# A change to a kernel

A Trainium2 kernel in Tile. Each change is traced through the code before it is run; then its result is given, and at the end why.

## The inputs

From the reference program:

~~~python
kernel_name = 'mk_conv_attn_hybrid_d4_conv_nchw96_3f3673'
~~~

The reference program's inputs, by name, type and shape:

~~~text
x: float32 [4, 96, 64, 64]
L0_conv_Win: float32 [192, 96]
L0_conv_conv_w: float32 [192, 1, 3, 3]
L0_conv_conv_b: float32 [192]
L0_conv_sel_w: float32 [4, 38, 192]
L0_conv_dt_w: float32 [4, 192, 6]
L0_conv_dt_b: float32 [4, 192]
L0_conv_A_logs: float32 [768, 16]
L0_conv_Ds: float32 [768]
L0_conv_ln_g: float32 [192]
L0_conv_ln_b: float32 [192]
L0_conv_Wout: float32 [96, 192]
L1_conv_w1: float32 [576, 96]
L1_conv_g1: float32 [576]
L1_conv_b1: float32 [576]
L1_conv_m1: float32 [576]
L1_conv_v1: float32 [576]
L1_conv_wd: float32 [576, 1, 3, 3]
L1_conv_gd: float32 [576]
L1_conv_bd: float32 [576]
L1_conv_md: float32 [576]
L1_conv_vd: float32 [576]
L1_conv_w2: float32 [96, 576]
L1_conv_g2: float32 [96]
L1_conv_b2: float32 [96]
L1_conv_m2: float32 [96]
L1_conv_v2: float32 [96]
L2_attn_w1: float32 [192, 96]
L2_attn_bn1_gamma: float32 [192]
L2_attn_bn1_beta: float32 [192]
L2_attn_bn1_mean: float32 [192]
L2_attn_bn1_var: float32 [192]
L2_attn_r: float32 [192, 192]
L2_attn_i: float32 [192, 192]
L2_attn_rb: float32 [192]
L2_attn_ib: float32 [192]
L2_attn_w2: float32 [96, 192]
L2_attn_bn2_gamma: float32 [96]
L2_attn_bn2_beta: float32 [96]
L2_attn_bn2_mean: float32 [96]
L2_attn_bn2_var: float32 [96]
L2_ffn_W1: float32 [384, 96]
L2_ffn_b1: float32 [384]
L2_ffn_W2: float32 [96, 384]
L2_ffn_b2: float32 [96]
L3_attn_Wqkv: float32 [96, 288]
L3_attn_bqkv: float32 [288]
L3_attn_Wff: float32 [96, 96]
L3_attn_bff: float32 [96]
L3_ffn_W1: float32 [384, 96]
L3_ffn_b1: float32 [384]
L3_ffn_W2: float32 [96, 384]
L3_ffn_b2: float32 [96]
~~~

## The kernel

This version passes the check below. Parts that the changes do not touch are left out, as marked.

~~~python
from contextlib import ExitStack
import numpy as np
import concourse.bass as bass
import concourse.tile as tile
from concourse import mybir
from concourse._compat import with_exitstack
F32 = mybir.dt.float32
F16 = mybir.dt.float16
F8 = mybir.dt.float8e5
AF = mybir.ActivationFunctionType
ALU = mybir.AluOpType
AX = mybir.AxisListType
PSUM = bass.MemoryType.PSUM
B, C, H, W = 4, 96, 64, 64
L = H * W
K, NS, R, DI = 4, 16, 6, 192
NE = R + 2 * NS
HID, NT1 = 576, 5
FF = 4 * C
CH = 512
NCH = L // CH
# ... lines 22 to 32 stand in the diff
COLS = [
    ("convb_a", 1), ("convb_b", 1), ("ds_a", 4), ("ds_b", 4), ("one", 1),
    ("lng_a", 1), ("lng_b", 1), ("lnb_a", 1), ("lnb_b", 1),
    ("gd", 5), ("bd", 5), ("md", 5), ("vd", 5),
    ("g2", 1), ("b2", 1), ("m2", 1), ("v2", 1),
    ("bn2_g", 1), ("bn2_b", 1), ("bn2_m", 1), ("bn2_v", 1),
    ("f2_b1", 3), ("f2_b2", 1), ("f3_b1", 3), ("f3_b2", 1), ("bff", 1),
]
PREP = [("alog", 96), ("wd", 6 * NG)]
ROWS = [
    ("convw", 9 * DI), ("g1", HID), ("b1", HID), ("m1", HID), ("v1", HID), ("g2", C), ("v2", C),
    ("bn1_g", DI), ("bn1_b", DI), ("bn1_m", DI), ("bn1_v", DI), ("bn2_g", C), ("bn2_v", C),
# ... lines 45 to 51 stand in the diff
    at, out = 0, {}
    for name, n in fields:
        out[name] = slice(at, at + n)
        at += n
    return out, at
COL, NCOL = _offsets(COLS)
PRE, NPRE = _offsets(PREP)
ROW, NROW = _offsets(ROWS)
CS, NCS = _offsets(CST)
@with_exitstack
def hybrid_kernel(ctx: ExitStack, tc: tile.TileContext, a: dict):
    nc = tc.nc
    mm = nc.tensor.matmul
    act = nc.scalar.activation
    load = nc.sync.dma_start
    store = nc.sync.dma_start
    pool = lambda name, bufs=1, **kw: ctx.enter_context(tc.tile_pool(name=name, bufs=bufs, **kw))
    small = pool("small")
# ... lines 70 to 84 stand in the diff
    cols = small.tile([128, NCOL], F32, name="cols")
    cst = small.tile([128, NCS], F32, name="cst")
    def const(name, rows=slice(0, 128)):
        return cst[rows, CS[name]]
    def col(name, i=0, rows=slice(0, 128)):
        at = COL[name].start + i
        return cols[rows, at : at + 1]
    def load_row(out, name):
        load(out, a["rows"][:, ROW[name]].partition_broadcast(out.shape[0]))
        return out
    def rsqrt(out, var):
        act(out, var, AF.Ln, bias=eps[: out.shape[0]])
        act(out, out, AF.Exp, scale=-0.5)
# ... lines 98 to 102 left out
    sp = pool("scan", bufs=2)
    bp = pool("beside", bufs=2)
    xp = small.tile([128, H + 2, W + 2], F32, name="xp")
    nc.gpsimd.memset(xp, 0.0)
    nc.gpsimd.memset(xp[C : C + 1], 1.0)
    xn = xp[:, 1 : H + 1, 1 : W + 1]
    def xn_rows(c, rows=128):
# ... lines 110 to 121 stand in the diff
        for i in range(sets):
            t = dram1.tile(shape, F32, name=f"{name}{i}")
            if zero is not None:
# ... lines 125 to 141 stand in the diff
        return t.rearrange("p (a b) -> p a b", a=RPC)
    def view(t, o, c):
# ... lines 144 to 149 stand in the diff
    aneg = small.tile([128, 96], F32, name="aneg")
    ds_a = small.tile([128, 1], F32, name="ds_a")
    ds_b = small.tile([64, 1], F32, name="ds_b")
    w1 = small.tile([128, HID], F32, name="w1")
    w2 = small.tile([128, NT1 + 1, C], F32, name="w2")
    wkv = small.tile([128, 2 * C], F32, name="wkv")
    wq = small.tile([C, C + 1], F32, name="wq")
    wff = small.tile([C, C], F32, name="wff")
    wa1 = small.tile([128, DI], F32, name="wa1")
    wa2 = small.tile([128, 2, C], F32, name="wa2")
    wout_bias = small.tile([C, 1], F32, name="wout_bias")
    wc_a = small.tile([128, C], F32, name="wc_a")
    wc_b = small.tile([128, C], F32, name="wc_b")
    rdid = small.tile([128, DI], F32, name="rdid")
    rib = small.tile([128, DI], F32, name="rib")
    m2 = small.tile([128, C], F32, name="m2")
    sd, td = (small.tile([128, NT1], F32, name=n) for n in ("sd", "td"))
    t2, ta2 = (small.tile([C, 1], F32, name=n) for n in ("t2", "ta2"))
    diags = dram1.tile([128, 6 * NG, 32], F32, name="diags")
    ffn = [(small.tile([128, FF], F8, name=f"w1q{n}"), small.tile([128, 3, C], F8, name=f"w2q{n}"),
            small.tile([128, 4], F32, name=f"bq{n}")) for n in range(2)]
    def side_by_side(*stages):
        stages = list(stages)
        while stages:
            for s in list(stages):
                did = next(s, None)
                if did is None:
# ... lines 177 to 179 left out
    def scratch(t):
        at = 0
        def take(parts, *shape):
            nonlocal at
            n = int(np.prod(shape))
            at += n
            out = t[:parts, at - n : at]
            return out if len(shape) == 1 else out.rearrange("p (a b) -> p a b", b=shape[1])
        return take
    def first_weights():
        take = scratch(big("weights"))
        win = take(128, DI)
        load(win, a["win_t"])
# ... lines 193 to 199 stand in the diff
        act(aneg, pre[:, PRE["alog"]], AF.Exp)
        nc.vector.tensor_scalar(aneg, aneg, -1.0, None, ALU.mult)
        nc.vector.reduce_sum(ds_a, cols[:, COL["ds_a"]], axis=AX.X)
        nc.vector.reduce_sum(ds_b, cols[:64, COL["ds_b"]], axis=AX.X)
    def later_weights():
        for t, n in ((w1, "w1_t"), (w2, "w2_t"), (wkv, "wkv"), (wq, "wq_t"), (wff, "wff"), (wa2, "wa2_t")):
            load(t, a[n])
        take = scratch(big("weights"))
        wo_a, wo_b = take(128, C), take(64, C)
        load(wo_a, a["wout_t"][0:128])
        load(wo_b, a["wout_t"][128:DI])
        p = bank()
        mm(p[:C, 0:1], lhsT=wo_a, rhs=col("lnb_a"), start=True, stop=False)
        mm(p[:C, 0:1], lhsT=wo_b, rhs=col("lnb_b", rows=slice(0, 64)), start=False, stop=True)
        nc.vector.tensor_copy(wout_bias, p[:C, 0:1])
        nc.vector.tensor_scalar(wo_a, wo_a, col("lng_a"), None, ALU.mult)
        nc.vector.tensor_scalar(wo_b, wo_b, col("lng_b", rows=slice(0, 64)), None, ALU.mult)
        for wc, lo in ((wc_a, 0), (wc_b, 128)):
            p = bank()
            mm(p[:, :C], lhsT=const("cen_a")[:, lo : lo + 128], rhs=wo_a, start=True, stop=False)
# ... lines 220 to 237 left out
        for part in range(3):
            n = 2 * NG
            dg = take(128, n, 32)
            at = PRE["wd"].start + n * part
# ... lines 242 to 263 left out
        for at in (0, 1):
            load(rib[64 * at : 64 * at + 1], a["rib"][at : at + 1])
            nc.vector.tensor_scalar(rib[64 * at : 64 * at + 1], rib[64 * at : 64 * at + 1], 64.0, None, ALU.mult)
        yield 3.0
        for n, (wq1, wq2, bq) in zip(("f2", "f3"), ffn):
            w1f, w2f = take(128, FF), take(128, 3, C)
            b8 = bp.tile([128, 4], F8, name="b8", bufs=1)
            load(w1f, a[f"{n}_w1_t"])
            load(w2f, a[f"{n}_w2_t"])
            nc.vector.tensor_copy(wq1, w1f, saturate=False)
            nc.vector.tensor_copy(wq2, w2f, saturate=False)
            at = COL[f"{n}_b1"].start
            nc.vector.tensor_copy(b8, cols[:, at : at + 4], saturate=False)
            nc.vector.tensor_copy(bq, b8)
            yield 2.0
        nc.vector.memset(m2, 0.0)
    def group_norm(b):
        def chunks():
            for c in range(NCH):
                t = tmp("x")[:C]
                load(t, a["x"][b][:, chunk(c)])
                yield c, t
# ... lines 286 to 293 stand in the diff
            nc.vector.bn_stats(st[:, c, :], t)
# ... lines 295 to 302 stand in the diff
        nc.vector.tensor_copy(gm[:, 0:1], p[:C, 0:1])
        nc.vector.tensor_sub(gm[:, 1:2], mv[:, 0:1], gm[:, 0:1])
        nc.vector.scalar_tensor_tensor(gm[:, 1:2], gm[:, 1:2], gm[:, 1:2], mv[:, 1:2], ALU.mult, ALU.add)
        p = bank()
        mm(p[:C, 0:1], lhsT=grp, rhs=gm[:, 1:2], start=True, stop=True)
        rsqrt(gm[:, 2:3], p[:C, 0:1])
        nc.vector.scalar_tensor_tensor(gm[:, 3:4], gm[:, 0:1], -1.0, gm[:, 2:3], ALU.mult, ALU.mult)
        for c, t in again:
            act(xp[:C, 1 + c * RPC : 1 + (c + 1) * RPC, 1 : W + 1], split(t),
                AF.Identity, scale=gm[:, 2:3], bias=gm[:, 3:4])
            yield 1.2
    def input_conv(u, c):
        ua, ub = u
        pa, pb = (bank(), bank()), bank()
        for t in range(9):
            dy, dx = divmod(t, 3)
            rhs = [xp[:, e * RPC + dy : e * RPC + dy + RPC, dx : dx + W] for e in (c, c + 1)]
# ... lines 320 to 324 left out
        for e in (0, 1):
            cs = chunk(c + e)
            act(ua[:, cs], pa[e], AF.Identity, bias=col("convb_a"))
            for dup in (0, 64):
                act(ub[dup : dup + 64, cs], pb[64 * e : 64 * e + 64], AF.Identity,
                    bias=col("convb_b", rows=slice(64 * e, 64 * e + 64)))
        with tc.high_priority():
            cs = slice(c * CH, (c + 2) * CH)
            act(ua[:, cs], ua[:, cs], AF.Silu)
            last = act(ub[:, cs], ub[:, cs], AF.Silu)
            with tc.issue_after(last.ins):
                nc.scalar.preload_act_table_set("natural_log_exp_and_others")
    def scan_inputs(b, u, o, c):
# ... lines 338 to 340 left out
        mm(p, lhsT=sel[:, o, 0, :], rhs=view(ua, o, c), start=True, stop=False)
        mm(p, lhsT=sel[:, o, 1, :], rhs=view(ub, o, c), start=False, stop=True)
        xd = tmp("xd")
        act(xd, p, AF.Identity, bias=col("one"))
# ... lines 345 to 347 left out
        for part in range(3):
            p = bank()
            if part < 2:
                mm(p, lhsT=dtw[:, o + 2 * part, 0:128], rhs=xd, start=True, stop=True)
                at = [(slice(0, 128), o + 2 * part, slice(0, 128))]
            else:
                for e in (0, 1):
                    mm(p[64 * e : 64 * e + 64], lhsT=dtw[:, o + 2 * e, 128:DI], rhs=xd, start=True, stop=True)
                at = [(slice(64 * e, 64 * e + 64), o + 2 * e, slice(128, DI)) for e in (0, 1)]
            z = tmp("z")
            act(z, p, AF.Abs)
            act(z, z, AF.Exp, scale=-1.0)
            act(z, z, AF.Ln, bias=1.0)
            yield 1.2
            nc.vector.scalar_tensor_tensor(p, p, 0.0, z, ALU.max, ALU.add)
            g = tmp("g")
            nc.vector.tensor_mul(split(g), split(p), view(ub if part == 2 else ua, o, c))
            nc.scalar.copy(z, p)
            yield 1.2
            for rows, k, ch in at:
                store(d_delta[k][i][c][ch], z[rows])
                store(d_du[k][i][c][ch], g[rows])
    def skip_term(b, u, c):
        for t, lo, d in ((u[0], 0, ds_a), (u[1], 128, ds_b)):
# ... lines 372 to 405 stand in the diff
        before = None
        for at, (k, n, c) in enumerate(steps):
            scanned[b] = at
            nxt = fresh(at + 1) if at + 1 < len(steps) else None
            if nxt is not None:
                if need is not None:
                    need(at + 1)
                load_states(nxt, 0)
# ... lines 414 to 452 stand in the diff
                                beside.pop(0)
# ... lines 454 to 470 stand in the diff
    def turn(b):
# ... lines 472 to 504 stand in the diff
            mm(p, lhsT=const("cen_a")[:, lo : lo + 128], rhs=y[0], start=True, stop=False)
            mm(p, lhsT=const("cen_b")[:, lo : lo + 128], rhs=y[1], start=False, stop=True)
            s = tmp("sq")
            act(s, p, AF.Square)
            q.append(s)
            yield 2.0
        v = bank()
        mm(v[:C], lhsT=const("mean_a"), rhs=q[0], start=True, stop=False)
        mm(v[:C], lhsT=const("mean_b"), rhs=q[1], start=False, stop=True)
        r = tmp("r")
        rsqrt(r[:C], v[:C])
        po = bank()
# ... lines 517 to 530 stand in the diff
            nc.vector.memset(ring[:, :, :, edge : edge + 1], 0.0)
        quads = [list(range(q, min(q + 4, NG))) for q in range(0, NG, 4)]
        slot = 0
        def hidden(xin, g):
            nonlocal slot
            p = bank()
            for r in range(4):
                mm(p[32 * r : 32 * r + 32], lhsT=w1[:, 32 * g : 32 * g + 32], rhs=xin[:, r : r + 15 : 2, 1 : W + 1],
                   start=True, stop=True)
            h = ring[:, slot % 11]
            slot += 1
# ... lines 542 to 548 stand in the diff
            yield 3.6
            for q, groups in enumerate(quads):
                coming = list(quads[q + 1]) if q + 1 < len(quads) else []
                here, ready = ready, []
                for out in ((0, 1) if len(groups) == 4 else (0,)):
                    where = [(i, out) for i in range(4)] if len(groups) == 4 else [(i, o) for o in (0, 1) for i in (0, 1)]
                    for _ in range(2):
                        if coming:
                            ready.append(hidden(xin, coming.pop(0)))
                    p = bank()
                    for dx in range(3):
                        for n, (i, o) in enumerate(where):
                            mm(p[32 * n : 32 * n + 32], lhsT=wd[:, groups[i], o, dx, :], rhs=here[i][:, :, dx : dx + W],
                               start=dx == 0, stop=dx == 2)
                    h = tmp("h2")
                    act(h, p, AF.Relu, bias=td[:, q : q + 1], scale=sd[:, q : q + 1])
                    h2.append(h)
                    yield 4.4
            o = [tmp("o"), tmp("o")]
            for out in (0, 1):
                po = bank()
                for q in range(NQ):
                    mm(po[:C], lhsT=w2[:, q, :], rhs=h2[2 * q + out], start=q == 0, stop=False)
                mm(po[:C], lhsT=w2[:, NQ + out, :], rhs=h2[2 * NQ], start=False, stop=True)
                yield 4.4
                for half in (0, 1):
                    nc.vector.scalar_tensor_tensor(
                        o[half].rearrange("p (r o w) -> p r o w", o=2, w=W)[:C, :, out, :],
                        split(po[:C])[:, 4 * half : 4 * half + 4, :], t2,
                        xin[:C, 8 * half + 1 + out : 8 * half + 8 + out : 2, 1 : W + 1], ALU.add, ALU.add,
                    )
            for half in (0, 1):
                store(d_x2[im][:C, chunk(2 * c + half)], o[half][:C])
                yield from layer_norm(o[half][:C], xn_rows(2 * c + half, C), C)
        def outputs(first, last):
            for c in range(first, last - 1, -1):
                yield from scan_output(b, c)
        yield from outputs(7, 5)
        for c in (3, 2, 1, 0):
            yield from side_by_side(rows(c), outputs(2 * c - 2, max(2 * c - 3, 0)) if c > 0 else iter(()))
    def layer_norm(x, out, rows=128):
        p = bank()
        mm(p, lhsT=const("cen", slice(0, x.shape[0])), rhs=x, start=True, stop=True)
        r = tmp("r")
        act(r, p, AF.Square)
        yield 1.2
        v = bank()
        mm(v, lhsT=const("mean"), rhs=r, start=True, stop=True)
        rsqrt(r, v)
        yield 1.2
        if out.dtype == F8:
            nc.vector.tensor_tensor(out, r, p, ALU.mult, saturate=False)
        else:
            nc.vector.tensor_mul(out, split(r[:rows]), split(p[:rows]))
# ... lines 603 to 609 stand in the diff
            mm(p, lhsT=wq1[:, m * 128 : (m + 1) * 128], rhs=xq, start=True, stop=True)
# ... lines 611 to 617 stand in the diff
            mm(p[:C], lhsT=wq2[:, m, :], rhs=hq[:, m, :], start=m == 0, stop=m == 2)
# ... lines 619 to 629 stand in the diff
        tok = xn.rearrange("p a b -> p b a")
        for hh in range(2):
            hs = slice(hh * C, (hh + 1) * C)
            d = big("d").rearrange("p (h n) -> p h n", h=C)
            for g in range(16):
                p = bank()
                for e in range(4):
                    for s in (0, 64):
                        mm(p[s : s + 64, e * C : (e + 1) * C], lhsT=tok[:, g * 4 + e, :], rhs=wa1[:, hs],
                           start=True, stop=True)
                yield 1.5
                nc.vector.scalar_tensor_tensor(
                    d[:, :, g * 4 : g * 4 + 4].rearrange("p h n -> p n h"),
                    p[:, : 4 * C].rearrange("p (n h) -> p n h", n=4), 0.0,
                    rdid[:, hs].unsqueeze(1).to_broadcast([128, 4, C]), ALU.max, ALU.mult,
                )
                if g == 0:
                    for at in (0, 64):
                        one = d[at : at + 1, :, 0]
                        nc.vector.tensor_add(one, one, rib[at : at + 1, hs])
# ... lines 650 to 660 left out
            for g in range(16):
# ... lines 662 to 667 left out
                act(f[:, :, g * 4 : g * 4 + 4].rearrange("p h k -> p k h"),
                    p[:, : 4 * C].rearrange("p (k h) -> p k h", k=4), AF.Relu)
            v = big("v").rearrange("p (n h) -> p n h", n=64)
            for g in range(C // 8):
                p = bank()
                for e in range(8):
                    for s in (0, 64):
                        mm(p[s : s + 64, e * 64 : (e + 1) * 64], lhsT=f[:, g * 8 + e, :],
                           rhs=const("r2")[:, s : s + 64], start=True, stop=True)
                yield 2.0
                nc.scalar.copy(v[:, :, g * 8 : g * 8 + 8].rearrange("p n h -> p h n"),
                               p.rearrange("p (h n) -> p h n", h=8))
            yf = big("y")[:, :L]
            y = yf.rearrange("p (a b) -> p a b", a=64)
            load(yf[C:], a["zeros"][: 128 - C])
            for g in range(8):
                tab = tmp("tab").rearrange("p (a b) -> p a b", a=8)
                load(tab, a["gtab"][:, g * 8 : g * 8 + 8, :])
                p = bank()
                for e in range(8):
                    mm(p[:C, e * 64 : (e + 1) * 64], lhsT=v[:, g * 8 + e, :], rhs=tab[:, e, :], start=True, stop=True)
# ... lines 689 to 725 stand in the diff
                nc.vector.tensor_add(vk, vk, pg[:C, :C])
        yield from spectral(b, layer_2_ffn_and_keys)
        nc.vector.tensor_mul(vk, vk, const("mask", slice(0, C)))
        p = bank()
        mm(p[:C, :C], lhsT=vk, rhs=wff, start=True, stop=True)
        m1 = bp.tile([C, C], F32, name="m1", bufs=1)
        nc.vector.tensor_copy(m1, p[:C, :C])
        p = bank()
        mm(p[: C + 1, :C], lhsT=wq, rhs=m1, start=True, stop=True)
        nc.vector.tensor_copy(m2[: C + 1], p[: C + 1, :C])
# ... lines 736 to 745 stand in the diff
        yield from group_norm(b)
        u = big("ua")[:, :L], big("ub")[:, :L]
        for c in range(0, NCH, 2):
            yield from input_conv(u, c)
            for e in (c, c + 1):
                yield from skip_term(b, u, e)
                yield from scan_inputs(b, u, 0, e)
                traced[0] += 1
        for c in range(NCH):
            yield from scan_inputs(b, u, 1, c)
            traced[0] += 1
    def tail(b):
        yield from turn(b)
        yield from conv_block(b)
    def run(stage):
        for _ in stage:
            pass
    traced = [0]
    first = front(0, traced)
    def need(n):
        while traced[0] < min(n + 1 if n < 2 * NCH else 2 * NCH, 2 * NCH):
            next(first, None)
    for b in range(B):
        if b == 0:
            beside = [(first, REST_WORK, TILES // 2), (later_weights(), PREP_WORK, TILES // 16),
                      (front(1, [0]), FRONT_WORK, 7 * TILES // 16)]
        else:
            tiles = TILES if b + 1 < B else 3 * TILES // 4
            total = MIDDLE_WORK + LAYERS_WORK + (FRONT_WORK if b + 1 < B else 0.0)
            share = lambda work: (work, work / total * tiles)
            beside = [(turn(b - 1), *share(20.0))]
            if b + 1 < B:
                beside.append((front(b + 1, [0]), *share(FRONT_WORK)))
            beside += [(conv_block(b - 1), *share(MIDDLE_WORK)), (layers_2_and_3(b - 1), *share(LAYERS_WORK))]
            if b + 1 == B:
# ... lines 781 to 788 stand in the diff
def _constants():
    f = np.float32
    i64 = np.arange(64)
    def pack(fields, width, values):
        out = np.zeros((128, width), f)
# ... lines 794 to 797 left out
    cen = np.eye(DI) - 1.0 / DI
    th = 2 * np.pi * np.outer(i64, i64) / 64
    c, s = np.cos(th), np.sin(th)
    r1 = np.block([[c, -s], [s, c]])
    r2 = np.block([[c, s], [-s, c]])
    padded = np.zeros((128, H + 2, W + 2), f)
# ... lines 804 to 810 stand in the diff
        "cen": np.pad(np.eye(C) - 1.0 / C, (0, 128 - C)), "mean": np.pad(np.full((C, C), 1.0 / C), (0, 128 - C)),
        "r1": r1, "r2": r2, "mask": np.kron(np.eye(6), np.full((16, 16), 0.25)),
    })
    phi = 2 * np.pi * (i64[:, None, None] * i64[None, :, None] / 4096 + i64[:, None, None] * i64[None, None, :] / 64)
    c, s = np.cos(phi) / 64, np.sin(phi) / 64
    etab = np.concatenate([np.concatenate([c, -s], 2), np.concatenate([s, c], 2)], 0)
    gtab = np.concatenate([c, -s], 0)
    return {"cst": cst, "etab": etab.astype(f), "gtab": gtab.astype(f), "zeros": np.zeros((64, L), f), "padded": padded}
def _layout(v):
    def column(x):
        x = np.asarray(x)
        x = x.reshape(x.shape[0], -1)
        return np.pad(x, ((0, 128 - x.shape[0]), (0, 0)))
    def tiles(x, n):
        x = np.asarray(x)
        x = np.pad(x, [(0, n * 128 - x.shape[0])] + [(0, 0)] * (x.ndim - 1))
        return np.moveaxis(x.reshape(n, 128, *x.shape[1:]), 0, 1)
    def rows128(x, first=0):
        return np.pad(x, [(first, 128 - first - x.shape[0])] + [(0, 0)] * (x.ndim - 1))
    l0 = {k[8:]: np.asarray(x) for k, x in v.items() if k.startswith("L0_conv_")}
# ... lines 831 to 835 left out
    ds = l0["Ds"].reshape(K, DI).T
    one = np.zeros(128, np.float32)
    one[[38, 102]] = 1.0
    wd = np.zeros((4, 32, NG, 2, 3), np.float32)
    for o in (0, 1):
        wd[o : o + 3, :, :, o] = l1["wd"].reshape(NG, 32, 3, 3).transpose(2, 1, 0, 3)
    w2 = tiles(l1["w2"].T, NT1)
    cols = {
        "convb_a": l0["conv_b"][:128], "convb_b": np.tile(l0["conv_b"][128:], 2), "one": one,
        "ds_a": ds[:128], "ds_b": ds[128:],
        "lng_a": l0["ln_g"][:128], "lng_b": l0["ln_g"][128:],
        "lnb_a": l0["ln_b"][:128], "lnb_b": l0["ln_b"][128:],
        "alog": l0["A_logs"].reshape(K, NI, 32, NJ, 4).transpose(2, 4, 0, 1, 3).reshape(128, 96),
        "wd": wd.reshape(128, -1),
        "bn2_g": l2["bn2_gamma"], "bn2_b": l2["bn2_beta"], "bn2_m": l2["bn2_mean"], "bn2_v": l2["bn2_var"],
        "bff": l3["bff"],
    }
    for n in ("gd", "bd", "md", "vd"):
        cols[n] = np.concatenate([tiles(l1[n], NT1)[:, :NQ], np.tile(l1[n][128 * NQ :], 2)[:, None]], 1)
    for n in ("g2", "b2", "m2", "v2"):
        cols[n] = l1[n]
    for n, w in ff.items():
        cols[f"{n}_b1"] = tiles(w["b1"], 3)
        cols[f"{n}_b2"] = w["b2"]
    rows = {
        "convw": l0["conv_w"].reshape(DI, 9).T, "g1": l1["g1"], "b1": l1["b1"], "m1": l1["m1"], "v1": l1["v1"], "g2": l1["g2"], "v2": l1["v2"],
        "bn1_g": l2["bn1_gamma"], "bn1_b": l2["bn1_beta"], "bn1_m": l2["bn1_mean"], "bn1_v": l2["bn1_var"],
        "bn2_g": l2["bn2_gamma"], "bn2_v": l2["bn2_var"],
        "rd": np.diagonal(l2["r"]), "id": np.diagonal(l2["i"]),
    }
    selw = np.roll(l0["sel_w"], -R, 1).transpose(2, 0, 1)
    dt = np.concatenate([l0["dt_w"].transpose(2, 0, 1), l0["dt_b"][None]], 0)
    sel = np.zeros((128, 2, 2, 128), np.float32)
    dtw = np.zeros((128, K, DI), np.float32)
    for k in range(K):
        at = 64 * (k // 2)
        sel[:, k % 2, 0, at : at + NE] = selw[:128, k]
        sel[:64, k % 2, 1, at : at + NE] = selw[128:, k]
        dtw[at + 2 * NS : at + NE + 1, k] = dt[:, k]
    wqkv, bqkv = l3["Wqkv"], l3["bqkv"]
    out = {
        "x": np.asarray(v["x"]).reshape(B, C, L),
        "cols": np.concatenate([column(cols[n]) for n, _ in COLS], 1),
        "pre": np.concatenate([column(cols[n]) for n, _ in PREP], 1),
        "rows": np.concatenate([np.asarray(rows[n]).reshape(1, -1) for n, _ in ROWS], 1),
        "win_t": rows128(l0["Win"].T),
        "sel": sel, "dtw": dtw,
        "wout_t": l0["Wout"].T,
        "w1_t": rows128(l1["w1"].T), "w2_t": np.concatenate([w2, np.roll(w2[:, NQ:], 64, 0)], 1),
        "wa1_t": l2["w1"].T, "wa2_t": rows128(l2["w2"].T.reshape(2, C, C).transpose(1, 0, 2)),
        "rib": np.stack([l2["rb"], l2["ib"]]),
# ... lines 887 to 909 left out
~~~

## The check

Each version is built for the chip and then run in the instruction-level simulator with its race detector on. The run must end, and the outputs must be finite and agree with the reference within bounds. A version can fail by a data race, a semaphore race, a deadlock, NaN or inf, wrong values, a read of memory that it has not written, or a refusal by the build. The simulator fills memory that was never written with NaN and refuses most reads of bytes that still belong to an earlier tile. Tile gives a tile its slot at its first write; tiles of one tag take their slots in the order in which the code first writes them, while other ready work may be reordered; a deadlock over slots is found when the kernel is built.

## Change 1, to the kernel above

~~~diff
--- before.py
+++ after.py
@@ -22,11 +22,11 @@
 RPC = CH // W
 NTOK = L // 128
 NI, NJ = DI // 32, NS // 4
-POOL_C = (1, 3, 6, 8, 10, 13, 15, 18, 20, 22)
 ROWB = 256
 TILES = K * NCH * NI * NJ
-SCAN = {"rep_d": 6, "rep_g": 6, "rep_B": 5, "rep_C": 5, "db": 3, "hs": 2, "hc": 7, "yt": 2}
-TMP = 11
+SCAN = {"rep_d": 3, "rep_g": 3, "rep_BC": 5, "db": 3, "hs": 2, "hc": 4}
+POOL_C = (1, 3, 6, 8, 10)
+TMP = 10
 KORDER = (0, 1, 3, 2)
 FRONT_WORK, REST_WORK, PREP_WORK, MIDDLE_WORK, LAYERS_WORK = 320.0, 260.0, 30.0, 410.0, 460.0
 NQ, NG, NPAIR = 4, HID // 32, H // 2
@@ -45,7 +45,7 @@
     ("rd", DI), ("id", DI),
 ]
 CST = [
-    ("ident", 128), ("cen_a", ROWB), ("cen_b", ROWB), ("stack", 32), ("diag", 32), ("grp", C), ("mean_a", C), ("mean_b", C),
+    ("ident", 128), ("two", 128), ("cen_a", ROWB), ("cen_b", ROWB), ("stack", 32), ("diag", 32), ("grp", C), ("mean_a", C), ("mean_b", C),
     ("cen", 128), ("mean", 128), ("r1", 128), ("r2", 128), ("mask", C),
 ]
 def _offsets(fields):
@@ -70,15 +70,22 @@
     psum = pool("psum", space=PSUM)
     dram1 = pool("dram1", space=bass.MemoryType.DRAM)
     dram2 = pool("dram2", bufs=2, space=bass.MemoryType.DRAM)
-    BANKS = {"mm": 3, "da": 2, "h": 2, "y": 1}
-    alone = []
+    BANKS = {"mm": 3, "y": 1}
+    alone, halves = [], []
     def turns(of):
         of.append(of.pop(0))
         return of[-1]
     def bank(tag="mm"):
         if alone and tag == "mm":
             tag = turns(alone)
+        if tag == "da":
+            if not halves:
+                t = bank_pair()
+                halves.extend([t[:, 1], t[:, 0]])
+            return halves.pop()
         return psum.tile([128, CH], F32, name=f"ps_{tag}", tag=tag, bufs=BANKS[tag])
+    def bank_pair():
+        return psum.tile([128, 2, CH], F32, name="ps_da", tag="da", bufs=2)
     tc.keep_in_program_order(nc.scalar.preload_act_table_set("natural_log_exp_and_others"))
     eps = small.tile([128, 1], F32, name="eps")
     nc.gpsimd.memset(eps, 1e-5)
@@ -110,12 +117,14 @@
         return xn[:rows, c * RPC : (c + 1) * RPC, :]
     def big(name):
         return bp.tile([128, 6144], F32, name=name, tag="big", bufs=2)
+    def pair(tag):
+        return sp.tile([128, 2, CH], F32, name=tag, tag=tag, bufs=SCAN[tag])
     spare = []
     def tmp(name):
         if alone:
             tag = turns(spare)
             if tag in SCAN:
-                return sp.tile([128, CH], F32, name=name, tag=tag, bufs=SCAN[tag])
+                return pair(tag)[:, 0]
         return bp.tile([128, CH], F32, name=name, tag="tmp", bufs=TMP)
     def images(name, shape, zero=None, sets=2):
         out = []
@@ -125,17 +134,14 @@
                 zero(t)
             out.append(t)
         return out
-    def zero_rows(t):
-        store(t[C:], a["zeros"][: 128 - C])
     d_delta = [images(f"delta{k}_", [NCH, DI, CH]) for k in range(K)]
     d_du = [images(f"du{k}_", [NCH, DI, CH]) for k in range(K)]
     d_bc = [images(f"bc{k}_", [NCH, 2 * NS, CH]) for k in range(K)]
-    d_y = [images(f"y{o}_", [NCH, DI, CH], sets=3 - o) for o in range(2)]
+    d_y = [images(f"y{k}_", [NCH, DI, CH]) for k in range(K)]
     d_yt = images("yt_", [NCH, DI, CH])
+    d_skip = images("skip_", [NCH, DI, CH], sets=3)
     d_x1 = images("x1_", [128, H + 2, W + 2], lambda t: store(t, a["padded"]))
-    d_x2 = images("x2_", [128, L], zero_rows)
-    d_x3 = images("x3_", [128, L], zero_rows)
-    d_x4 = images("x4_", [128, L], zero_rows)
+    d_x2, d_half, d_x4 = (images(n, [C, L]) for n in ("x2_", "half_", "x4_"))
     def chunk(c):
         return slice(c * CH, (c + 1) * CH)
     def split(t):
@@ -144,6 +150,7 @@
         if o == 0:
             return split(t[:, chunk(c)])
         return t.rearrange("p (h w) -> p w h", h=H)[:, c * RPC : (c + 1) * RPC, :]
+    ident16 = small.tile([C, C], F16, name="ident16")
     sel = small.tile([128, 2, 2, 128], F32, name="sel")
     dtw = small.tile([128, K, DI], F32, name="dtw")
     taps = small.tile([128, 9, DI], F32, name="taps")
@@ -193,7 +200,9 @@
         load_row(taps.rearrange("p t d -> p (t d)"), "convw")
         load(sel, a["sel"])
         load(dtw, a["dtw"])
-        load(cst, a["cst"])
+        load(cst[:, : CS["grp"].start], a["cst"][:, : CS["grp"].start])
+        load(cst[:, CS["grp"].stop :], a["cst"][:, CS["grp"].stop :])
+        nc.vector.tensor_copy(ident16, const("ident", slice(0, C))[:, :C])
         nc.vector.tensor_mul(taps, taps, win.unsqueeze(1).to_broadcast([128, 9, DI]))
         pre = take(128, NPRE)
         load(pre, a["pre"])
@@ -286,8 +295,7 @@
         st = bp.tile([C, NCH, nc.vector.BN_STATS_DIM], F32, name="gn_st", bufs=1)
         again = list(chunks()) if b == 0 else chunks()
         if b == 0:
-            grp = bp.tile([C, C], F32, name="grp", bufs=1)
-            load(grp, a["cst"][:C, CS["grp"]])
+            load(cst[:, CS["grp"]], a["cst"][:, CS["grp"]])
             load(cols, a["cols"])
             first_weights()
         for c, t in again if b == 0 else chunks():
@@ -295,8 +303,7 @@
             yield 1.2
         mv = bp.tile([C, 2], F32, name="gn_mv", bufs=1)
         nc.vector.bn_aggr(mv, st.rearrange("p c s -> p (c s)"))
-        if b > 0:
-            grp = const("grp", slice(0, C))
+        grp = const("grp", slice(0, C))
         gm = bp.tile([C, 4], F32, name="gn_g", bufs=1)
         p = bank()
         mm(p[:C, 0:1], lhsT=grp, rhs=mv[:, 0:1], start=True, stop=True)
@@ -372,34 +379,33 @@
             m = d.shape[0]
             s = tmp("skip")
             act(s[:m], t[:m, chunk(c)], AF.Copy, scale=d)
-            store(d_y[0][b % 3][c][lo : lo + m], s[:m])
+            store(d_skip[b % 3][c][lo : lo + m], s[:m])
             yield 0.7
     scanned = [0] * B
-    PASSES = ((0, 1, 2, 3), (4, 5))
-    def buffer(tag):
-        return sp.tile([128, CH], F32, name=tag, tag=tag, bufs=SCAN[tag])
+    PASSES = ((0, 1), (2,))
     def scan(b, beside, need=None):
         owed = 0.0
         im = b % 2
         steps = [(k, n, NCH - 1 - n if k >= 2 else n) for k in KORDER for n in range(NCH)]
         def load_states(s, j):
             k, _, c = s["step"]
-            for name, at in (("B", 4 * j), ("C", NS + 4 * j)):
-                t = buffer(f"rep_{name}")
-                load(t, d_bc[k][im][c][at : at + 4].unsqueeze(0).to_broadcast([32, 4, CH]))
-                s[name][j] = t
+            t = pair("rep_BC")
+            of = d_bc[k][im][c].rearrange("(e j s) l -> j s e l", e=2, s=4)[j]
+            load(t, of.unsqueeze(0).to_broadcast([32, 4, 2, CH]))
+            s["BC"][j] = t
         def load_channels(s, i):
             k, _, c = s["step"]
             for name, of in (("d", d_delta), ("g", d_du)):
-                t = buffer(f"rep_{name}")
-                load(t, of[k][im][c][32 * i : 32 * i + 32].unsqueeze(1).to_broadcast([32, 4, CH]))
+                t = pair(f"rep_{name}")
+                of = of[k][im][c][64 * i : 64 * i + 64].rearrange("(e p) l -> p e l", e=2)
+                load(t, of.unsqueeze(1).to_broadcast([32, 4, 2, CH]))
                 s[name][i] = t
         def fresh(at):
-            return {"step": steps[at], "B": {}, "C": {}, "d": {}, "g": {}}
+            return {"step": steps[at], "BC": {}, "d": {}, "g": {}}
         if need is not None:
             need(0)
         cur = fresh(0)
-        for i in range(NI):
+        for i in range(NI // 2):
             load_channels(cur, i)
         for j in range(NJ):
             load_states(cur, j)
@@ -414,39 +420,39 @@
             order = slice(None, None, -1) if k >= 2 else slice(None)
             end = 0 if k >= 2 else CH - 1
             after = sp.tile([128, NI * NJ], F32, name="state") if n < NCH - 1 else None
-            dest = d_y[k % 2][b % (3 - k % 2)][c]
-            t = 0
-            for chans in PASSES:
-                rows = 32 * len(chans)
-                yt = buffer("yt")
-                here = dest[32 * chans[0] : 32 * chans[0] + rows]
-                if k != 1:
-                    load(yt[:rows], here)
+            dest = d_y[k][im][c]
+            u = 0
+            for pairs in PASSES:
+                rows = 64 * len(pairs)
                 y = bank("y")
                 for j in range(NJ):
-                    hcs = []
-                    for i in chans:
-                        pool_c = t in POOL_C
-                        av = (k * NI + i) * NJ + j
-                        da = bank("da")
-                        act(da, cur["d"][i], AF.Exp, scale=aneg[:, av : av + 1])
-                        db = buffer("db")
-                        nc.gpsimd.tensor_mul(db, cur["g"][i], cur["B"][j])
-                        h = buffer("hs") if pool_c else bank("h")
-                        nc.vector.tensor_tensor_scan(
-                            h[:, order], da[:, order], db[:, order],
-                            0.0 if n == 0 else before[:, t : t + 1], ALU.mult, ALU.add,
-                        )
+                    sums = []
+                    for i in pairs:
+                        pool_c = u in POOL_C
+                        av = (k * NI + 2 * i) * NJ + j
+                        da = bank_pair()
+                        for e in (0, 1):
+                            at_a = av + e * NJ
+                            act(da[:, e], cur["d"][i][:, e], AF.Exp, scale=aneg[:, at_a : at_a + 1])
+                        db = pair("db")
+                        both = lambda t: t.unsqueeze(1).to_broadcast([128, 2, CH])
+                        nc.gpsimd.tensor_mul(db, cur["g"][i], both(cur["BC"][j][:, 0]))
+                        h = pair("hs") if pool_c else da
+                        for e in (0, 1):
+                            nc.vector.tensor_tensor_scan(
+                                h[:, e, order], da[:, e, order], db[:, e, order],
+                                0.0 if n == 0 else before[:, 2 * u + e : 2 * u + e + 1], ALU.mult, ALU.add,
+                            )
                         if after is not None:
-                            nc.scalar.copy(after[:, t : t + 1], h[:, end : end + 1])
-                        hc = buffer("hc")
-                        (nc.gpsimd if pool_c else nc.vector).tensor_mul(hc, h, cur["C"][j])
-                        hcs.append((i % 4, hc))
+                            nc.scalar.copy(after[:, 2 * u : 2 * u + 2], h[:, :, end])
+                        hc = pair("hc")
+                        (nc.gpsimd if pool_c else nc.vector).tensor_mul(hc, h, both(cur["BC"][j][:, 1]))
+                        sums += [((2 * i + e) % 4, hc[:, e]) for e in (0, 1)]
                         if nxt is not None and j == NJ - 1:
                             load_channels(nxt, i)
-                        t += 1
+                        u += 1
                         if beside:
-                            owed += beside[0][1] / beside[0][2]
+                            owed += 2.0 * beside[0][1] / beside[0][2]
                         while owed > 0.0 and beside:
                             did = next(beside[0][0], None)
                             if did is None:
@@ -454,17 +460,15 @@
                             else:
                                 owed -= did
                     with ExitStack() as behind, tc.high_priority(1500):
-                        for q, hc in reversed(hcs):
+                        for q, hc in reversed(sums):
                             m = mm(y[32 * q : 32 * q + 32], lhsT=const("stack"), rhs=hc,
                                    start=j == 0, stop=j == NJ - 1)
                             behind.enter_context(tc.issue_after(m.ins))
-                    if nxt is not None and len(chans) == 2 and j < NJ - 1:
+                    if nxt is not None and len(pairs) == 1 and j < NJ - 1:
                         load_states(nxt, j + 1)
-                if k == 1:
-                    nc.scalar.copy(yt[:rows], y[:rows])
-                else:
-                    nc.vector.tensor_add(yt[:rows], yt[:rows], y[:rows])
-                store(here, yt[:rows])
+                yt = sp.tile([128, CH], F32, name="yt")
+                nc.scalar.copy(yt[:rows], y[:rows])
+                store(dest[128 * pairs[0] // 2 : 128 * pairs[0] // 2 + rows], yt[:rows])
             before = after
             cur = nxt
         scanned[b] = len(steps)
@@ -472,33 +476,55 @@
         im = b % 2
         while scanned[b] < 3 * NCH:
             yield 2.0
-        parts = [(big("ya")[:, :L], 0, 128), (big("yb")[:64, :L], 128, 64)]
-        for t, lo, rows in parts:
-            load(t.rearrange("p (c l) -> p c l", c=NCH), d_y[1][im][:, lo : lo + rows, :].rearrange("c p l -> p c l"))
+        parts = [big("ya"), big("yb")]
+        for t, k in zip(parts, (1, 3)):
+            load(t[:, :L].rearrange("p (c l) -> p c l", c=NCH), d_y[k][im][:, :128, :].rearrange("c p l -> p c l"))
+        for half, t in enumerate(parts):
+            for at, k in ((0, 1), (64, 3)):
+                load(t[at : at + 64, L:].rearrange("p (c l) -> p c l", c=NCH // 2),
+                     d_y[k][im][NCH // 2 * half : NCH // 2 * half + NCH // 2, 128:, :].rearrange("c p l -> p c l"))
+        by_row = lambda t, c: t.rearrange("p (w h) -> p h w", h=H)[:, c * RPC : (c + 1) * RPC, :]
         for c in reversed(range(NCH)):
-            for t, lo, rows in parts:
-                p = bank()[:rows]
-                mm(split(p), lhsT=const("ident", slice(0, rows))[:, :rows],
-                   rhs=t.rearrange("p (w h) -> p h w", h=H)[:, c * RPC : (c + 1) * RPC, :], start=True, stop=True)
-                s = tmp("yrow")[:rows]
-                nc.scalar.copy(s, p)
-                yield 1.2
-                store(d_yt[im][c][lo : lo + rows], s)
+            p = bank()
+            for n, t in enumerate(parts):
+                mm(split(p), lhsT=const("ident"), rhs=by_row(t[:, :L], c), start=n == 0, stop=n == 1)
+            s = tmp("yrow")
+            nc.scalar.copy(s, p)
+            yield 2.0
+            store(d_yt[im][c][:128], s)
+            p = bank()[:64]
+            for half, t in enumerate(parts):
+                mm(split(p)[:, :, 32 * half : 32 * half + 32], lhsT=const("two")[:, :64], rhs=by_row(t[:, L:], c),
+                   start=True, stop=True)
+            s = tmp("yrow")[:64]
+            nc.scalar.copy(s, p)
+            yield 1.2
+            store(d_yt[im][c][128:], s)
     def scan_output(b, c):
         im = b % 2
         while scanned[b] < 4 * NCH - c:
             yield 2.0
+        parts = [of[c] for of in (d_skip[b % 3], d_yt[im], d_y[0][im], d_y[2][im])]
         y = []
-        for lo, rows in ((0, 128), (128, 64)):
-            p = bank()
-            for n, of in enumerate((d_yt[im], d_y[0][b % 3])):
-                s = tmp("ypart")[:rows]
-                load(s, of[c][lo : lo + rows])
-                mm(p, lhsT=const("ident", slice(0, rows)), rhs=s, start=n == 0, stop=n == 1)
-            s = tmp("yrow")
-            nc.scalar.copy(s, p)
-            y.append(s)
-            yield 2.0
+        p = bank()
+        for n, of in enumerate(parts):
+            s = tmp("ypart")
+            load(s, of[:128])
+            mm(p, lhsT=const("ident"), rhs=s, start=n == 0, stop=n == 3)
+        s = tmp("yrow")
+        nc.scalar.copy(s, p)
+        y.append(s)
+        yield 3.6
+        p = bank()
+        for n in (0, 2):
+            s = tmp("ypart")
+            for e in (0, 1):
+                load(s[64 * e : 64 * e + 64], parts[n + e][128:])
+            mm(p, lhsT=const("two"), rhs=s, start=n == 0, stop=n == 2)
+        s = tmp("yrow")
+        nc.scalar.copy(s, p)
+        y.append(s)
+        yield 2.0
         q = []
         for lo in (0, 128):
             p = bank()
@@ -517,14 +543,15 @@
         mm(po[:C], lhsT=wc_a, rhs=y[0], start=True, stop=False)
         mm(po[:C], lhsT=wc_b, rhs=y[1], start=False, stop=True)
         yield 4.0
-        nc.vector.tensor_mul(r[:C], r[:C], po[:C])
         x = tmp("xc")
         load(x[:C], a["x"][b][:, chunk(c)])
-        nc.vector.scalar_tensor_tensor(x[:C], r[:C], wout_bias, x[:C], ALU.add, ALU.add)
+        nc.vector.tensor_mul(po[:C], r[:C], po[:C])
+        nc.vector.scalar_tensor_tensor(x[:C], po[:C], wout_bias, x[:C], ALU.add, ALU.add)
         store(d_x1[im][:C, 1 + c * RPC : 1 + (c + 1) * RPC, 1 : W + 1], split(x[:C]))
     def conv_block(b):
         im = b % 2
-        wd = big("wd")[:, : 6 * NG * 32].rearrange("p (g o x m) -> p g o x m", g=NG, o=2, x=3)
+        held = big("wd")
+        wd = held[:, : 6 * NG * 32].rearrange("p (g o x m) -> p g o x m", g=NG, o=2, x=3)
         load(wd.rearrange("p g o x m -> p (g o x) m"), diags)
         ring = big("h1")[:, : 11 * 8 * (W + 2)].rearrange("p (s r w) -> p s r w", s=11, r=8)
         for edge in (0, W + 1):
@@ -542,7 +569,8 @@
             act(h[:, :, 1 : W + 1], split(p), AF.Relu)
             return h
         def rows(c):
-            xin = bp.tile([128, 18, W + 2], F32, name="xin")
+            at = 6 * NG * 32 + c % 2 * 18 * (W + 2)
+            xin = held[:, at : at + 18 * (W + 2)].rearrange("p (r w) -> p r w", r=18)
             load(xin, d_x1[im][:, 16 * c : 16 * c + 18, :])
             h2 = []
             ready = [hidden(xin, g) for g in quads[0]]
@@ -603,7 +631,7 @@
     def feed_forward(x, weights):
         wq1, wq2, bq = weights
         xq = bp.tile([128, CH], F8, name="xq")
-        yield from layer_norm(x, xq)
+        yield from layer_norm(x[:C], xq)
         hq = bp.tile([128, 3, CH], F8, name="hq", bufs=1)
         for m in range(3):
             p = bank()
@@ -611,7 +639,7 @@
             acc = bp.tile([128, CH], F16, name="acc16")
             nc.scalar.copy(acc, p)
             yield 1.2
-            nc.vector.tensor_scalar(acc, acc, bq[:, m : m + 1], 0.0, ALU.add, ALU.max)
+            act(acc, acc, AF.Relu, bias=bq[:, m : m + 1])
             nc.scalar.activation(hq[:, m, :], acc, AF.Copy, saturate=False)
         p = bank()
         for m in range(3):
@@ -619,11 +647,15 @@
         acc = bp.tile([128, CH], F16, name="acc16")
         nc.scalar.copy(acc[:C], p[:C])
         yield 1.2
-        nc.vector.tensor_scalar(acc[:C], acc[:C], bq[:C, 3:4], None, ALU.add)
-        nc.vector.tensor_add(x[:C], x[:C], acc[:C])
+        act(acc[:C], acc[:C], AF.Identity, bias=bq[:C, 3:4])
+        p = bank()
+        mm(p[:C], lhsT=ident16, rhs=acc[:C], start=True, stop=False)
+        mm(p[:C], lhsT=const("ident", slice(0, C))[:, :C], rhs=x[:C], start=False, stop=True)
+        nc.scalar.copy(x[:C], p[:C])
+        yield 1.4
     def load_x(src, c):
         x = tmp("xc")
-        load(x, src[:, chunk(c)])
+        load(x[:C], src[:C, chunk(c)])
         return x
     def spectral(b, then):
         im = b % 2
@@ -689,37 +721,35 @@
                 yield 2.0
                 nc.scalar.copy(y[:C, :, g * 8 : g * 8 + 8].rearrange("p a b -> p b a"),
                                p[:C].rearrange("p (b a) -> p b a", b=8))
-            for c in range(NCH):
-                x = load_x(d_x2[im] if hh == 0 else d_x3[im], c)
-                p = bank()
-                mm(p[:C], lhsT=wa2[:, hh, :], rhs=yf[:, chunk(c)], start=True, stop=True)
-                yield 1.2
-                nc.vector.scalar_tensor_tensor(x[:C], p[:C], ta2 if hh == 0 else 0.0, x[:C], ALU.add, ALU.add)
-                if hh == 0:
-                    store(d_x3[im][:C, chunk(c)], x[:C])
-                else:
-                    yield from then(c, x)
+            if hh == 0:
+                store(d_half[im][:, :], yf[:C])
+        for c in range(NCH):
+            x, first = load_x(d_x2[im], c), load_x(d_half[im], c)
+            p = bank()
+            mm(p[:C], lhsT=wa2[:C, 0, :], rhs=first[:C], start=True, stop=False)
+            mm(p[:C], lhsT=wa2[:, 1, :], rhs=yf[:, chunk(c)], start=False, stop=False)
+            mm(p[:C], lhsT=const("ident", slice(0, C))[:, :C], rhs=x[:C], start=False, stop=True)
+            act(x[:C], p[:C], AF.Identity, bias=ta2)
+            yield 2.6
+            yield from then(c, x)
     def layers_2_and_3(b):
         im = b % 2
         vk = bp.tile([C, C], F32, name="vk", bufs=1)
         def layer_2_ffn_and_keys(c, x):
             yield from feed_forward(x, ffn[0])
             store(d_x4[im][:C, chunk(c)], x[:C])
-            yield from layer_norm(x, xn_rows(c, C), C)
-            kvs = []
-            for t in range(CH // 128):
+            yield from layer_norm(x[:C], xn_rows(c, C), C)
+            pg = bank()
+            last = CH // 128 - 1
+            for t in range(last + 1):
                 at = c * RPC + t * 2
                 p = bank()
                 for e in (0, 1):
                     mm(p[64 * e : 64 * e + 64, : 2 * C], lhsT=xn[:, at + e, :], rhs=wkv, start=True, stop=True)
-                kv = bp.tile([128, 2 * C], F32, name="kv", bufs=4)
+                kv = bp.tile([128, 2 * C], F32, name="kv", bufs=2)
                 nc.scalar.copy(kv, p[:, : 2 * C])
-                kvs.append(kv)
                 yield 1.0
-            pg = bank()
-            for t, kv in enumerate(kvs):
-                mm(pg[:C, :C], lhsT=kv[:, C : 2 * C], rhs=kv[:, :C], start=t == 0, stop=t == len(kvs) - 1)
-            yield 1.0
+                mm(pg[:C, :C], lhsT=kv[:, C : 2 * C], rhs=kv[:, :C], start=t == 0, stop=t == last)
             if c == 0:
                 nc.vector.tensor_copy(vk, pg[:C, :C])
             else:
@@ -736,10 +766,9 @@
         for c in range(NCH):
             x = load_x(d_x4[im], c)
             p = bank()
-            mm(p[:C], lhsT=m2, rhs=xn_rows(c), start=True, stop=True)
-            nc.vector.scalar_tensor_tensor(
-                x[:C], p[:C], col("bff", rows=slice(0, C)), x[:C], ALU.add, ALU.add
-            )
+            mm(p[:C], lhsT=m2, rhs=xn_rows(c), start=True, stop=False)
+            mm(p[:C], lhsT=const("ident", slice(0, C))[:, :C], rhs=x[:C], start=False, stop=True)
+            act(x[:C], p[:C], AF.Identity, bias=col("bff", rows=slice(0, C)))
             yield from feed_forward(x, ffn[1])
             store(a["out"][b][:, chunk(c)], x[:C])
     def front(b, traced):
@@ -781,8 +810,8 @@
                 beside.append((tail(b), MIDDLE_WORK, TILES // 4))
         scan(b, beside, need if b == 0 else None)
         if b + 1 == B:
-            alone += ["mm", "da", "mm", "h", "mm", "da", "h", "y"]
-            spare += ["tmp", "rep_d", "rep_g", "tmp", "rep_B", "rep_C", "hc"]
+            alone += ["mm", "da", "da", "mm", "mm", "da", "da", "y"]
+            spare += ["tmp", "rep_d", "tmp", "rep_BC", "tmp", "hc"]
         for stage in beside:
             run(stage[0])
     run(layers_2_and_3(B - 1))
@@ -804,7 +833,7 @@
     padded[C, 1:-1, 1:-1] = 1.0
     wide = np.pad(cen, ((0, 0), (0, ROWB - DI)))
     cst = pack(CS, NCS, {
-        "ident": np.eye(128), "cen_a": wide[:128], "cen_b": wide[128:],
+        "ident": np.eye(128), "two": np.tile(np.eye(64, 128), (2, 1)), "cen_a": wide[:128], "cen_b": wide[128:],
         "stack": np.repeat(np.eye(32), 4, 0), "diag": np.tile(np.eye(32), (4, 1)),
         "grp": np.kron(np.eye(32), np.full((3, 3), 1.0 / 3.0)),
         "mean_a": np.full((128, C), 1.0 / DI), "mean_b": np.full((64, C), 1.0 / DI),
~~~

### Trace

1. Hunks in order.
 - Constants: `SCAN` becomes pairs with rep_d 3, rep_g 3, rep_BC 5, db 3, hs 2, hc 4. `POOL_C` is shortened and `TMP` goes 11 to 10.
 - `CST` gains "two".
 - PSUM tags: mm 3, y 1, da as a two-bank pair ×2. Tag h goes.
 - `tmp` takes half a pair when alone.
 - DRAM: `d_y` per k, new `d_skip` and `d_half`. x2 and x4 have C rows.
 - `ident16` is new. The cst load is split, and grp is loaded in `group_norm`.
 - Scan works on channel pairs and stores each direction separately.
 - `turn` sums k=1 and k=3. `scan_output` sums four parts.
 - `xin` lives in the tail of `held`.
 - The feed-forward, spectral and final residuals move to PE and ScalarE.
 - `pg` is opened before the kv loop, and kv has 2 slots.
 - `alone` and `spare` are changed.

2. PSUM: 3 + 1 + 2·2 = 8 banks of 8. Each half of a pair is 512 fp32, one bank, so every `mm` output stays inside a bank. It fits.

3. SBUF per partition.
 - Growth: db +6K, hs +4K, hc +2K, "two" +0.5K, ident16 +0.2K.
 - Shrinkage: tmp −2K, xin 2·4768 B, kv −1.5K, grp −0.4K. rep_* is unchanged at 12+12+20K.
 - The sum is slightly below before.
 - `held` needs 3456 + 2·1188 = 5832 of 6144 columns. In bounds.

4. Scan indices.
 - `load_channels` for pair i puts channel 64i+32e+p at partition 4p+s. `at_a = av + e*NJ` selects old index 2i+e.
 - First unit u=0 uses i=0, j=0, columns 0 and 1. The last of pass 0 is u=7 (i=1, j=3), and the last overall is u=11, columns 22 and 23 of a 24-wide `state`.
 - `(2*i+e) % 4` gives quadrants 0..3, then 0 and 1 for i=2. Store rows are 0:128, then 128*2//2 = 128 to 192. All match.

5. Are the scan operands legal? For non-Pool units `h = da`, with the scan reading da (PSUM) and db (SBUF): one PSUM tensor input, as the Trainium skill's PSUM page permits. For Pool units h is `pair("hs")` in SBUF, so GpSimd never touches PSUM. The copy of `h[:, :, end]` crosses two banks on ScalarE, and the advanced-details page allows several banks in one read.

6. Scan slots.
 - rep_d: three are held, and the next one's i loads right after the last use of the current i at j=3.
 - rep_BC: four current plus nxt 0 make 5. nxt j+1 follows the last use of j in pass (2,).
 - hc: two pairs per j against 4 slots.
 No blockage here. The 4-D source of the BC load is shape-consistent, [32,4,2,512] onto [128,2,512]. The skill states no dimension limit for it, so this stays a small risk.

7. DRAM order. `turn` waits for `scanned >= 24`, when k=1 and k=3 are done. `scan_output(c)` waits for 32−c, when k=2 chunk c (step 31−c) has been stored. Two sets of `d_y` suffice, because `run(stage[0])` finishes conv_block(b) before scan(b+2). `d_skip` has three.

8. `turn` and sums. L: holds 2048 = 4·512 columns for each half, and rows 0–63 (k=1) plus 64–127 (k=3) are summed by `two[:, :64]`. In `scan_output`, `np.eye(64,128)` makes output rows 64–127 zero, so y[1] is fully written. Values agree.

9. Can `TMP = 10` hold conv_block's live tiles? During scans `alone` is empty, so every `tmp` shares one tag. `side_by_side(rows(c), outputs(...))` appears to alternate one `next` each; its last lines are left out, and the printed `for s in list(stages)` suggests it.
 - NG = 18 gives quads 4,4,4,4,2, so nine `h2` tiles, all read only by the later `po` matmuls.
 - rows call #1 writes none; call #k has written k−1.
 - scan_output calls: #1 y0, #2 y1, #3 sq0, #4 sq1, #5 v/r/po, #6 x and then y0 of the next chunk, #7 y1, #8 sq0, #9 sq1.

10. Middle trip, c=3, outputs(4,3). After rows #8 and outputs #8, live are h2[0..6] (7), y0, y1 and sq0 (3): ten. rows #9 needs h2[7], the eleventh. y0 and y1 are held until `po` of call #10; sq0 is held until `mm(v[:C], lhsT=const("mean_a"), rhs=q[0], ...)`, also call #10.

11. First with 11 slots, as a check on the passing code. h2[7] takes the eleventh. sq1 (outputs #9) then wants a twelfth, which looks like a deadlock. Correction: ready work may move ahead. The mm tag's next first writes are the bank for sq1, the bank for h2[8], then v: exactly 3 slots. The first matmul into v needs only sq0, so it can run early and free sq0, and sq1 gets its slot. Then v's second matmul frees sq1 for h2[8], and po frees y0 and y1 for r. So 11 just works.

12. Now with 10. h2[7] has no slot, so its activation cannot run and its bank stays held. The next banks in first-write order are sq1's p (its Square waits behind h2[7] in the tmp order) and h2[8]'s p (its Relu waits likewise). The three mm banks are all held, and v would be the fourth, so sq0 is never freed. The h2 tiles wait on rows' `po`, which is later still in mm order. Tags da and y serve no `bank()` call here. The circle is closed: tmp waits on v, v on an mm bank, and the mm banks on tmp.

13. Does the change relieve this elsewhere? New `scan_output` keeps five yields (3.6, 2.0, 2.0, 2.0, 4.0), so the alignment is the same. `xin` was never in tag tmp. The new yparts are freed by their own matmuls. Nothing lowers the peak.

14. Remaining places.
 - pg is held over three p banks, one of three mm slots, and the others drain. When alone, it spans at most five requests of a cycle of eight.
 - Halves of a da pair are consecutive da requests, and the third pair comes seven or more requests later.
 - `wa2[:C, 0]` with `first[:C]`, the zeroed rows of yf, and `ident16` with fp16 acc are written before use.
 - Slices `x[:C]` avoid unwritten rows after `load_x`.

15. Weighing: values, banks, PSUM rules and DRAM order hold. The one fault met is the tmp ring one slot short in conv_block beside a scan, a cycle of slots the build would find. It rests on strict alternation in the left-out lines and on the first-write order. The forecast is a deadlock at build time. The next risk is the wider DMA patterns.

Verdict before the run: it deadlocks (chance of passing: 42 in 100).

### Result

The version deadlocked.

~~~text
DeadlockException: Deadlock detected!
Tile h2_11582 (needed by I-11583, InstActivation from kernel.py::592) is waiting for a slot of tag 'tmp' of pool 'beside' (bufs=10); all of that tag's slots are held by h2_11098, h2_11188, h2_11245, h2_11302, h2_11367, h2_11461, h2_11532, sq_11556, yrow_11420, yrow_11487.
Tile ps_mm_11653 (needed by I-11654, InstMatmult from kernel.py::538) is waiting for a slot of tag 'mm' of pool 'psum' (bufs=3); all of that tag's slots are held by ps_mm_11569, ps_mm_11609, ps_mm_11614.
Tile yt_19524 (needed by I-19525, InstTensorCopy from kernel.py::470) is waiting for a slot of tag 'yt' (without tag= or offset=, a tile's tag is its name) of pool 'scan' (bufs=2); all of that tag's slots are held by yt_19254, yt_19363.
Tile ps_y_19527 (needed by I-19543, InstMatmult from kernel.py::464) is waiting for a slot of tag 'y' of pool 'psum' (bufs=1); all of that tag's slots are held by ps_y_19369.
Tile rep_g_19803 (needed by I-19804, InstDMACopy from kernel.py::401) is waiting for a slot of tag 'rep_g' (without tag= or offset=, a tile's tag is its name) of pool 'scan' (bufs=3); all of that tag's slots are held by rep_g_19496, rep_g_19514, rep_g_19596.
Tile rep_d_19801 (needed by I-19802, InstDMACopy from kernel.py::401) is waiting for a slot of tag 'rep_d' (without tag= or offset=, a tile's tag is its name) of pool 'scan' (bufs=3); all of that tag's slots are held by rep_d_19494, rep_d_19512, rep_d_19594.
Tile rep_BC_19859 (needed by I-19860, InstDMACopy from kernel.py::394) is waiting for a slot of tag 'rep_BC' (without tag= or offset=, a tile's tag is its name) of pool 'scan' (bufs=5); all of that tag's slots are held by rep_BC_19366, rep_BC_19545, rep_BC_19563, rep_BC_19582, rep_BC_19623.
Tile hc_19635 (needed by I-19636, InstTensorTensor from kernel.py::449) is waiting for a slot of tag 'hc' (without tag= or offset=, a tile's tag is its name) of pool 'scan' (bufs=4); all of that tag's slots are held by hc_19537, hc_19555, hc_19574, hc_19592.
[cut]
~~~

## Trying a fix

Step 12 found it: h2_11582 is h2[7], refused by the ten `tmp` slots (seven h2, sq_11556, two yrow), and ps_mm_11653 meets three held `mm` banks. `TMP = 10` set it off; the eleventh slot needs room, taken from `kv` and `acc16`. The message is cut.

~~~diff
--- before.py
+++ after.py
@@ -27,5 +27,5 @@
 SCAN = {"rep_d": 3, "rep_g": 3, "rep_BC": 5, "db": 3, "hs": 2, "hc": 4}
 POOL_C = (1, 3, 6, 8, 10)
-TMP = 10
+TMP = 11
 KORDER = (0, 1, 3, 2)
 FRONT_WORK, REST_WORK, PREP_WORK, MIDDLE_WORK, LAYERS_WORK = 320.0, 260.0, 30.0, 410.0, 460.0
@@ -637,5 +637,5 @@
             p = bank()
             mm(p, lhsT=wq1[:, m * 128 : (m + 1) * 128], rhs=xq, start=True, stop=True)
-            acc = bp.tile([128, CH], F16, name="acc16")
+            acc = bp.tile([128, CH], F16, name="acc16", bufs=1)
             nc.scalar.copy(acc, p)
             yield 1.2
@@ -645,5 +645,5 @@
         for m in range(3):
             mm(p[:C], lhsT=wq2[:, m, :], rhs=hq[:, m, :], start=m == 0, stop=m == 2)
-        acc = bp.tile([128, CH], F16, name="acc16")
+        acc = bp.tile([128, CH], F16, name="acc16", bufs=1)
         nc.scalar.copy(acc[:C], p[:C])
         yield 1.2
@@ -747,5 +747,5 @@
                 for e in (0, 1):
                     mm(p[64 * e : 64 * e + 64, : 2 * C], lhsT=xn[:, at + e, :], rhs=wkv, start=True, stop=True)
-                kv = bp.tile([128, 2 * C], F32, name="kv", bufs=2)
+                kv = bp.tile([128, 2 * C], F32, name="kv", bufs=1)
                 nc.scalar.copy(kv, p[:, : 2 * C])
                 yield 1.0
~~~

With eleven slots h2[7] is written, its bank serves v, and v's first matmul frees sq0. The slot costs 2048 B; single `acc16` and `kv` return 1024 + 768 B, leaving the printed total 256 B below the original. Both have their last use before the next first write, so one slot suffices. Risks are a different alignment in the last batch's tail, a later deadlock that the cut message hides, and a value fault not yet run. Passing is likelier than not. Chance of passing: 77 in 100.

The patched version was refused by the build.

~~~text
ValueError: Unable to balance aps with more than 3 dims for APs rep_BC_336 and bc0_0_95 with shapes [128, 2, 1, 512] and [32, 4, 2, 512]; aps [[1024, 128], [512, 2], [1, 1], [1, 512]] and [[0, 32], [512, 4], [8192, 2], [1, 512]]
  Generated at kernel.py:394
  line 935, in kernel: with tile.TileContext(nc) as tc:
~~~

### A second try, on top of the first

The first fault is gone: scheduling now ends, and the build shows a fault that it hid. At kernel.py:394 the load into rep_BC_336 cannot be balanced within three dims. Its source is [[0, 32], [512, 4], [8192, 2], [1, 512]]: the 32 repeats, the four states, e (B or C, 16 rows of 512 apart) and the column, none of which merge. The pair's destination has 128 partitions, two halves and 512 columns. `load_channels` has the same slip: channel step 512, repeat step 0 over four, e step 16384, then 512 columns. The change set it off by loading both halves in one DMA. The repair keeps the pair tiles and issues one load per half, whose source has three dims, as before the change.

~~~diff
--- before.py
+++ after.py
@@ -391,6 +391,7 @@
             k, _, c = s["step"]
             t = pair("rep_BC")
-            of = d_bc[k][im][c].rearrange("(e j s) l -> j s e l", e=2, s=4)[j]
-            load(t, of.unsqueeze(0).to_broadcast([32, 4, 2, CH]))
+            for e in (0, 1):
+                at = NS * e + 4 * j
+                load(t[:, e], d_bc[k][im][c][at : at + 4].unsqueeze(0).to_broadcast([32, 4, CH]))
             s["BC"][j] = t
         def load_channels(s, i):
@@ -398,6 +399,7 @@
             for name, of in (("d", d_delta), ("g", d_du)):
                 t = pair(f"rep_{name}")
-                of = of[k][im][c][64 * i : 64 * i + 64].rearrange("(e p) l -> p e l", e=2)
-                load(t, of.unsqueeze(1).to_broadcast([32, 4, 2, CH]))
+                for e in (0, 1):
+                    at = 64 * i + 32 * e
+                    load(t[:, e], of[k][im][c][at : at + 32].unsqueeze(1).to_broadcast([32, 4, CH]))
                 s[name][i] = t
         def fresh(at):
~~~

Each load now writes `t[:, e]`, 128 partitions by 512 columns, from the three-dim source that the passing kernel used, and rows 16e + 4j and 64i + 32e equal the old rearranged indices. Slots and tile sizes stay the same. More DMAs could shift the schedule, and no run has yet tested values, races or the later operands' shapes; the other printed DMAs of the change keep three dims or fewer. Passing is likely. Chance of passing: 80 in 100.

The patched version passed the check.

The run confirms the patched version as a whole in the simulator; it was not run on a chip. The patch cures both faults. It gives up the cut of `TMP`, the second slots of `kv` and `acc16` and so their overlap, and the single DMA per pair. No run tested alone the `load_channels` split, which the build's message does not name, or whether eleven slots would fit without the two slots taken away.

## Why change 1 failed

Two rules decide the case. The first comes from the check's text: slots of one tag are given at first write, in the code's order, so a full `tmp` can hold `mm` banks whose readers need `tmp` slots. In the passing kernel the eleventh slot took h2[7], which let v's bank be written.

The second comes from the build's refusal: a DMA whose two sides need more than three dims after balancing is not built. Before the change each load filled one [128, CH] tile from a source of three dims. The pair layout added e as a fourth dim, which did not merge with any of the others.

On a chip. The build stops while the instructions are being ordered, so no program exists and nothing reaches a chip.

The trace in hindsight. The cause was right. Steps 10 and 12 decided it. Step 10 is false in "Middle trip, c=3": `for c in (3, 2, 1, 0)` makes c=3 the first trip. The tile counts there recount correctly. Steps 9 and 10 rested on strict alternation in left-out lines of `side_by_side`; the holders fit it. Which c stopped the build is not printed, likely 3. Step 11's account of eleven slots agrees with the passing kernel and with the patched version. Step 6 called the 4-D source of the BC load a small risk; it was the second fault, and the loads of `load_channels` had the same shape. With both split, the patched version passed, so its values and DRAM order hold in the check.

To carry over. When a shared tag loses even one slot, count the live tiles of all interleaved generators at their worst alignment, and follow the first-write order of the PSUM tag too, since a full `tmp` and a full `mm` can wait on each other. When tiles are paired, count the dims of each DMA that fills them as well.
